# A change to a kernel

A Trainium2 kernel in Tile for eight cores. Each change is traced through the code before it is run; then its result is given, and at the end why.

## The inputs

From the reference program:

~~~python
kernel_name = 'mk_flamingo_gated_d1_seqx_r4_4de3cc'
~~~

The reference program's inputs, by name, type and shape, before any split over the cores:

~~~text
x: bfloat16 [16, 256, 512]
ctx_2048: bfloat16 [16, 256, 512]
g_xattn: bfloat16 [1]
g_ffn: bfloat16 [1]
L0_xattn_Wh: bfloat16 [4, 128, 128]
L0_xattn_wg_w: bfloat16 [512, 512]
L0_xattn_wo_w: bfloat16 [512, 512]
L0_xattn_gn_gamma: bfloat16 [512]
L0_xattn_gn_beta: bfloat16 [512]
L0_ffn_gate_w: bfloat16 [8, 512]
L0_ffn_expert_gate: bfloat16 [8, 352, 512]
L0_ffn_expert_up: bfloat16 [8, 352, 512]
L0_ffn_expert_down: bfloat16 [8, 512, 352]
L0_ffn_shared_gate: bfloat16 [704, 512]
L0_ffn_shared_up: bfloat16 [704, 512]
L0_ffn_shared_down: bfloat16 [512, 704]
~~~

## The kernel

This version passes the check below.

~~~python
import numpy as np
import concourse.bass as bass
from concourse import mybir
F32 = mybir.dt.float32
BF = mybir.dt.bfloat16
ACT = mybir.ActivationFunctionType
OP = mybir.AluOpType
AX = ("core_a", "core_b", "hbm")
X = mybir.AxisListType.X
GROUPS = [list(range(8))]
C = 112
ET = mybir.EngineType
def input_shard_spec():
    return {"x": (None, AX, None)}
def _decay_table():
    H, S = 4, 256
    gam = 1.0 - 2.0 ** (-5.0 - np.arange(H, dtype=np.float64))
    idx = np.arange(S, dtype=np.float64)
    expo = idx[None, :] - idx[:, None]
    D = np.where(expo[None] <= 0, gam[:, None, None] ** np.minimum(expo, 0)[None], 0.0)
    D = D / np.sqrt(D.sum(axis=-1))[:, None, :] / np.sqrt(128.0)
    t = D.reshape(H, 8, 32, 2, 128).transpose(1, 4, 0, 3, 2)
    return np.ascontiguousarray(t.reshape(8, 128, H * 2 * 32)).astype(np.float32)
def _consts():
    c = np.zeros((128, 128 * 3 + C), np.float32)
    c[:, 0:128] = np.eye(128)
    c[:, 128:256] = np.triu(np.ones((128, 128)), 1)
    c[:, 256:384] = 1.0
    c[:, 384:] = np.arange(C)[None, :]
    return c
def kernel(tc, ins, outs):
    nc = tc.nc
    out = outs[0]
    x = ins["x"].rearrange("b s d -> (b s) d")
    ctx = ins["ctx_2048"].rearrange("b s d -> (b s) d")
    eg = ins["L0_ffn_expert_gate"].rearrange("e i h -> (e i) h")
    eu = ins["L0_ffn_expert_up"].rearrange("e i h -> (e i) h")
    ed = ins["L0_ffn_expert_down"].rearrange("e h i -> (e h) i")
    table = nc.inline_tensor(_decay_table(), name="decay_table")
    consts_d = nc.inline_tensor(_consts(), name="small_consts")
    pid = nc.gpsimd.partition_id()
    with tc.sbuf_pool(name="cst", bufs=1) as cst, tc.sbuf_pool(name="wts", bufs=1) as wts, \
            tc.sbuf_pool(name="pha", bufs=1) as pa, tc.psum_pool(name="ps", bufs=2) as ps:
        cons = cst.tile([128, 384 + C], BF, name="cons")
        ident, tri, ones, iota = cons[:, 0:128], cons[:, 128:256], cons[:, 256:384], cons[:, 384:384 + C]
        g2b = cst.tile([128, 2], BF, name="g2b")
        tg = cst.tile([128, 2], F32, name="tg")
        gnv = cst.tile([8, 128], BF, name="gnv")
        gb = cst.tile([128, 8], F32, name="gb")
        gamf, betf = gb[:, 0:4], gb[:, 4:8]
        ones512 = cst.tile([128, 128], BF, name="ones512")
        nc.vector.memset(ones512[:], 1.0 / 512)
        mhalf = cst.tile([128, 4], F32, name="mhalf")
        gw = cst.tile([8, 512], BF, name="gw")
        gwT = cst.tile([128, 4, 8], BF, name="gwT")
        x1 = cst.tile([128, 4, 512], F32, name="x1")
        hT = cst.tile([128, 4, 512], BF, name="hT")
        wgT_p = [wts.tile([128, 4, 704], BF, name=f"wge{e}") for e in range(4)]
        wuT_p = [wts.tile([128, 4, 704], BF, name=f"wue{e}") for e in range(4)]
        wdT_p = [wts.tile([128, 3, 1024], BF, name=f"wde{e}") for e in range(4)]
        wgT_e = [wgT_p[e // 2][:, :, (e % 2) * 352:(e % 2 + 1) * 352] for e in range(8)]
        wuT_e = [wuT_p[e // 2][:, :, (e % 2) * 352:(e % 2 + 1) * 352] for e in range(8)]
        wdT_e = [wdT_p[e // 2][:, :, (e % 2) * 512:(e % 2 + 1) * 512] for e in range(8)]
        wgT_s = wts.tile([128, 4, 704], BF, name="wgs")
        wuT_s = wts.tile([128, 4, 704], BF, name="wus")
        wdT_s = wts.tile([128, 6, 512], BF, name="wds")
        def mi(dt=F32, shape=(128, 512)):
            return ps.tile(list(shape), dt, name="mi", tag="mi", bufs=2)
        xs = pa.tile([128, 4, 512], BF, name="xs")
        Wh = pa.tile([128, 4, 128], BF, name="Wh")
        wg = pa.tile([128, 4, 512], BF, name="wg", tag="wg")
        wo = pa.tile([128, 4, 512], BF, name="wo")
        mask = pa.tile([128, 256], F32, name="mask")
        V = pa.tile([128, 32, 512], BF, name="V", tag="V")
        pct_cm = tc.sbuf_pool(name="pct", bufs=1)
        pct = pct_cm.__enter__()
        pieces = [2, 4, 4, 4, 2]
        cT, owner = [], []
        for i, n in enumerate(pieces):
            t = pct.tile([128, 4, n * 256], BF, name=f"cT{i}")
            cT.append(t)
            owner += [(t, k * 256) for k in range(n)]
        def load_ct(i):
            r0 = sum(pieces[:i]) * 256
            nc.sync.dma_start_transpose(out=cT[i][:], in_=ctx[r0:r0 + pieces[i] * 256, :])
        nc.sync.dma_start(out=xs[:, 0:2, :], in_=x[0:256, :].rearrange("(j p) d -> p j d", p=128))
        nc.sync.dma_start(out=xs[:, 2:4, :], in_=x[256:512, :].rearrange("(j p) d -> p j d", p=128))
        nc.gpsimd.dma_start(out=cons[:], in_=consts_d[:, :])
        nc.sync.dma_start(out=Wh[:], in_=ins["L0_xattn_Wh"].rearrange("h d e -> d h e"))
        load_ct(0)
        nc.gpsimd.dma_start(out=mask[:], in_=table[bass.ds(pid, 1), :, :].rearrange("o p f -> (o p) f"))
        load_ct(1)
        load_ct(2)
        nc.sync.dma_start(out=wg[:], in_=ins["L0_xattn_wg_w"].rearrange("(k p) j -> p k j", p=128))
        load_ct(3)
        load_ct(4)
        nc.sync.dma_start(out=wo[:], in_=ins["L0_xattn_wo_w"].rearrange("(k p) j -> p k j", p=128))
        nc.sync.dma_start_transpose(out=wgT_s[:], in_=ins["L0_ffn_shared_gate"][:, :])
        nc.sync.dma_start_transpose(out=wuT_s[:], in_=ins["L0_ffn_shared_up"][:, :])
        nc.sync.dma_start_transpose(out=wdT_s[:, 0:5, :], in_=ins["L0_ffn_shared_down"][:, 0:640])
        nc.sync.dma_start_transpose(out=wdT_s[:, 5:6, :], in_=ins["L0_ffn_shared_down"][:, 576:704])
        for e in range(4):
            nc.sync.dma_start_transpose(out=wgT_p[e][:], in_=eg[e * 704:(e + 1) * 704, :])
            nc.sync.dma_start_transpose(out=wuT_p[e][:], in_=eu[e * 704:(e + 1) * 704, :])
            nc.sync.dma_start_transpose(out=wdT_p[e][:, 0:2, :], in_=ed[e * 1024:(e + 1) * 1024, 0:256])
            nc.sync.dma_start_transpose(out=wdT_p[e][:, 2:3, :], in_=ed[e * 1024:(e + 1) * 1024, 224:352])
        sched = tc.manual_schedule(engines={ET.PE, ET.DVE, ET.Activation, ET.Pool})
        sched.__enter__()
        warm = cst.tile([128, 1], F32, name="warm")
        nc.vector.memset(warm[:], 0.0)
        nc.scalar.activation(warm[:], warm[:], ACT.Silu)
        nc.scalar.dma_start(out=gnv[0:4, :], in_=ins["L0_xattn_gn_gamma"].rearrange("(k p) -> k p", p=128))
        nc.scalar.dma_start(out=gnv[4:8, :], in_=ins["L0_xattn_gn_beta"].rearrange("(k p) -> k p", p=128))
        nc.scalar.dma_start(out=gw[:], in_=ins["L0_ffn_gate_w"][:, :])
        nc.scalar.dma_start(out=g2b[:, 0:1], in_=ins["g_xattn"].rearrange("(o n) -> o n", o=1).to_broadcast([128, 1]))
        nc.scalar.dma_start(out=g2b[:, 1:2], in_=ins["g_ffn"].rearrange("(o n) -> o n", o=1).to_broadcast([128, 1]))
        nc.vector.memset(mhalf[:], -0.5)
        nc.vector.memset(ones512[:], 1.0 / 512)
        AT = pa.tile([128, 8, 32], BF, name="AT")
        sc = ps.tile([128, 8, 32], F32, name="sc", tag="y", bufs=1)
        def scores(b):
            t, bo = owner[b]
            for h in range(4):
                for tt in range(2):
                    nc.tensor.matmul(sc[:, h * 2 + tt, :], lhsT=t[:, h, bo + tt * 128: bo + tt * 128 + 128],
                                     rhs=qT[:, h, b * 32:(b + 1) * 32], start=(b == 0 and h == 0 and tt == 0), stop=(b == 15),
                                     skip_group_check=True)
        def values(b, act=False):
            t, bo = owner[b]
            for tt in range(2):
                vp = ps.tile([128, 512], F32, name="vp", tag="vg", bufs=3)
                for h in range(4):
                    nc.tensor.matmul(vp[:, h * 128:(h + 1) * 128], lhsT=t[:, h, bo + tt * 128: bo + tt * 128 + 128],
                                     rhs=Wh[:, h, :], start=True, stop=True)
                (nc.vector.tensor_copy if tt and not act else nc.scalar.copy)(V[:, b * 2 + tt, :], vp[:])
        xl = pa.tile([128, 4, 512], BF, name="xl", tag="xlw")
        xlT = pa.tile([128, 4, 512], BF, name="xlT", tag="xlT")
        st = pa.tile([128, 4, 6], F32, name="st")
        mv = pa.tile([128, 4, 2], F32, name="mv")
        rs = pa.tile([128, 4], F32, name="rs")
        whT = pa.tile([128, 4, 128], BF, name="whT")
        Mh = pa.tile([128, 4, 128], BF, name="Mh")
        qT = pa.tile([128, 4, 512], BF, name="qT", tag="qT")
        tp = mi(BF)
        for h in range(4):
            nc.tensor.transpose(tp[:, h * 128:(h + 1) * 128], Wh[:, h, :], ident)
        nc.scalar.copy(whT[:].rearrange("p h e -> p (h e)"), tp[:])
        mp = mi()
        for h in range(4):
            nc.tensor.matmul(mp[:, h * 128:(h + 1) * 128], lhsT=whT[:, h, :], rhs=whT[:, h, :], start=True, stop=True)
        nc.scalar.copy(Mh[:].rearrange("p h e -> p (h e)"), mp[:])
        for j in range(4):
            nc.vector.bn_stats(st[:, j, :], xs[:, j, :])
            nc.vector.bn_aggr(mv[:, j, :], st[:, j, :])
            if j % 2:
                js = slice(j - 1, j + 1)
                nc.vector.tensor_scalar(rs[:, js], mv[:, js, 1], 1e-5, None, OP.add)
                nc.gpsimd.tensor_tensor(rs[:, js], rs[:, js], mhalf[:, js], OP.pow)
        for j in range(4):
            nc.vector.tensor_scalar(xl[:, j, :], xs[:, j, :], mv[:, j, 0:1], rs[:, j:j + 1], OP.subtract, OP.mult)
        values(0)
        for h in range(4):
            tp = mi(BF)
            for j in range(4):
                nc.tensor.transpose(tp[:, j * 128:(j + 1) * 128], xl[:, j, h * 128:(h + 1) * 128], ident)
            (nc.vector.tensor_copy if h % 2 else nc.scalar.copy)(xlT[:, h, :], tp[:])
        values(1)
        for h in range(4):
            qp = mi()
            nc.tensor.matmul(qp[:], lhsT=Mh[:, h, :], rhs=xlT[:, h, :], start=True, stop=True)
            (nc.vector.tensor_copy if h % 2 else nc.scalar.copy)(qT[:, h, :], qp[:])
        for b in range(2, 10):
            values(b)
            scores(b - 2)
        nc.scalar.activation(tg[:], g2b[:], ACT.Tanh)
        scores(8)
        scores(9)
        tp = mi(BF, (128, 40))
        nc.tensor.transpose(tp[:, 0:8], gnv[:], cons[0:8, 0:8])
        for k in range(4):
            nc.tensor.transpose(tp[:, 8 + k * 8:16 + k * 8], gw[:, k * 128:(k + 1) * 128], cons[0:8, 0:8])
        nc.vector.tensor_copy(gb[:], tp[:, 0:8])
        nc.vector.tensor_copy(gwT[:].rearrange("p k e -> p (k e)"), tp[:, 8:40])
        wT = pa.tile([128, 4, 512], BF, name="wT", tag="xlw")
        bW = pa.tile([128, 4, 512], BF, name="bW")
        def gate_w(j):
            wp = mi()
            for k in range(4):
                nc.tensor.matmul(wp[:], lhsT=wg[:, k, j * 128:(j + 1) * 128], rhs=xlT[:, k, :], start=(k == 0), stop=(k == 3))
            nc.scalar.activation(wT[:, j, :], wp[:], ACT.Relu)
            nc.vector.tensor_scalar(bW[:, j, :], wT[:, j, :], betf[:, j:j + 1], None, OP.mult)
            nc.vector.tensor_scalar(wT[:, j, :], wT[:, j, :], gamf[:, j:j + 1], None, OP.mult)
        for j in range(4):
            gate_w(j)
        for b in range(10, 14):
            scores(b)
        values(10)
        values(11)
        scores(14)
        scores(15)
        am = pa.tile([128, 256], F32, name="am")
        nc.vector.tensor_tensor(am[:], sc[:].rearrange("p a s -> p (a s)"), mask[:], OP.mult)
        nc.vector.scalar_tensor_tensor(am[:], am[:], -1.0, am[:], OP.mult, OP.max)
        nc.vector.tensor_scalar(AT[:].rearrange("p a s -> p (a s)"), am[:], 1.0, None, OP.max)
        values(12, True)
        values(13, True)
        base = x1
        def base_of(j):
            bp = mi()
            for k in range(4):
                nc.tensor.matmul(bp[:], lhsT=bW[:, k, j * 128:(j + 1) * 128], rhs=wo[:, k, :], start=(k == 0), stop=(k == 3))
            nc.vector.scalar_tensor_tensor(base[:, j, :], bp[:], tg[:, 0:1], xs[:, j, :], OP.mult, OP.add)
        oso = [pa.tile([128, 2, 4, 256], BF, name="oso", tag="xlT"), pa.tile([128, 2, 4, 256], BF, name="oso1")]
        def attend(hf):
            Os = oso[hf][:, 0, :, :]
            for hp in range(2):
                oT = ps.tile([128, 2, 256], F32, name="oT", tag="oa", bufs=2)
                for hi in range(2):
                    h = hp * 2 + hi
                    for b in range(8):
                        for tt in range(2):
                            nc.tensor.matmul(oT[:, hi, b * 32:(b + 1) * 32], lhsT=V[:, (hf * 8 + b) * 2 + tt, h * 128:(h + 1) * 128],
                                             rhs=AT[:, h * 2 + tt, :], start=(tt == 0), stop=(tt == 1))
                (nc.vector.tensor_copy if hp and not hf else nc.scalar.copy)(Os[:, hp * 2:hp * 2 + 2, :], oT[:])
        attend(0)
        base_of(0)
        values(14, True)
        values(15, True)
        pct_cm.__exit__(None, None, None)
        with tc.sbuf_pool(name="pm", bufs=1) as pm:
            hh = pa.tile([128, 4, 512], BF, name="hh", tag="qT")
            G2 = pa.tile([128, 2, 4, 256], BF, name="G2", tag="wg")
            gst = [pm.tile([128, 3, 2], F32, name="gst", bufs=2) for _ in range(2)]
            rs2 = [pm.tile([128, 2], F32, name="rs2", bufs=2) for _ in range(2)]
            st2 = [pm.tile([128, 2, 6], F32, name="st2", bufs=2) for _ in range(2)]
            mv2 = [pm.tile([128, 2, 2], F32, name="mv2", bufs=2) for _ in range(2)]
            def center(hf):
                cs = slice(hf * 256, hf * 256 + 256)
                G, Os, Oq = G2[:, hf, :, :], oso[hf][:, 0, :, :], oso[hf][:, 1, :, :]
                mu = mi(F32, (128, 256))
                for h in range(4):
                    nc.tensor.matmul(mu[:], lhsT=ones512[:], rhs=Os[:, h, :], start=(h == 0), stop=(h == 3))
                for hp in range(2):
                    hs = slice(hp * 2, hp * 2 + 2)
                    nc.vector.tensor_tensor(Os[:, hs, :], Os[:, hs, :], mu[:].rearrange("p (o t) -> p o t", o=1).to_broadcast([128, 2, 256]), OP.subtract)
                    nc.scalar.activation(Oq[:, hs, :], Os[:, hs, :], ACT.Square, scale=1.0 / 64.0)
                for hp in range(2):
                    hs = slice(hp * 2, hp * 2 + 2)
                    nc.vector.tensor_tensor(G[:, hs, :], Os[:, hs, :], wT[:, hs, cs], OP.mult)
            def stats(hf):
                Oq = oso[hf][:, 1, :, :]
                sp = mi(F32, (128, 2))
                for j in range(2):
                    for h in range(4):
                        nc.tensor.matmul(sp[:, j:j + 1], lhsT=Oq[:, h, j * 128:(j + 1) * 128], rhs=ones[:, 0:1],
                                         start=(h == 0), stop=(h == 3))
                g = gst[hf]
                nc.vector.tensor_scalar(g[:, 0, :], sp[:], 4096.0 / 512, 1e-3, OP.mult, OP.add)
                nc.gpsimd.tensor_tensor(g[:, 1, :], g[:, 0, :], mhalf[:, 0:2], OP.pow)
            def project_mm(hf):
                p1s = []
                for j in range(2):
                    p1 = mi() if hf else ps.tile([128, 512], F32, name="p1", tag="vg", bufs=3)
                    for k in range(4):
                        nc.tensor.matmul(p1[:], lhsT=G2[:, hf, k, j * 128:(j + 1) * 128], rhs=wo[:, k, :], start=(k == 0), stop=(k == 3))
                    p1s.append(p1)
                return p1s
            def project_x1(hf, p1s):
                j0 = hf * 2
                nc.vector.tensor_scalar(gst[hf][:, 2, :], gst[hf][:, 1, :], tg[:, 0:1], None, OP.mult)
                for j in range(2):
                    nc.vector.scalar_tensor_tensor(x1[:, j0 + j, :], p1s[j][:], gst[hf][:, 2, j:j + 1], base[:, j0 + j, :], OP.mult, OP.add)
                    nc.vector.bn_stats(st2[hf][:, j, :], x1[:, j0 + j, :])
                    nc.vector.bn_aggr(mv2[hf][:, j, :], st2[hf][:, j, :])
                nc.vector.tensor_scalar(rs2[hf][:], mv2[hf][:, :, 1], 1e-5, None, OP.add)
                nc.gpsimd.tensor_tensor(rs2[hf][:], rs2[hf][:], mhalf[:, 0:2], OP.pow)
            def norm2(hf):
                j0 = hf * 2
                nb = pm.tile([128, 1], F32, name="nb", bufs=2)
                nc.vector.scalar_tensor_tensor(nb[:], mv2[hf][:, 1, 0:1], -1.0, rs2[hf][:, 1:2], OP.mult, OP.mult)
                nc.vector.tensor_scalar(hh[:, j0, :], x1[:, j0, :], mv2[hf][:, 0, 0:1], rs2[hf][:, 0:1], OP.subtract, OP.mult)
                nc.scalar.activation(hh[:, j0 + 1, :], x1[:, j0 + 1, :], ACT.Identity, scale=rs2[hf][:, 1:2], bias=nb[:])
            def transpose_hh(hf):
                j0 = hf * 2
                for j in range(2):
                    tp = mi(BF)
                    for h in range(4):
                        nc.tensor.transpose(tp[:, h * 128:(h + 1) * 128], hh[:, j0 + j, h * 128:(h + 1) * 128], ident)
                    (nc.scalar.copy if j else nc.vector.tensor_copy)(hT[:, :, (j0 + j) * 128:(j0 + j + 1) * 128], tp[:].rearrange("p (h t) -> p h t", h=4))
            cwb = pm.tile([128, 4, 8], BF, name="cwb")
            Ph = [pa.tile([128, 2, 8, C], BF, name="Ph", tag="bW"), None]
            sl = pm.tile([128, 2, 8], F32, name="sl")
            S = {}
            rt = {}
            bc = lambda a: a.to_broadcast([128, 2, 8])
            def logits_mm(hf):
                j0 = hf * 2
                lp = mi(F32, (128, 2, 8))
                for j in range(2):
                    for k in range(4):
                        nc.tensor.matmul(lp[:, j, :], lhsT=hT[:, k, (j0 + j) * 128:(j0 + j + 1) * 128], rhs=gwT[:, k, :], start=(k == 0), stop=(k == 3))
                r = pm.tile([128, 6, 2, 8], F32, name="r", bufs=2)
                lg, tt_, ee, sel, posm, m8 = (r[:, i, :, :] for i in range(6))
                selb = pm.tile([128, 2, 8], BF, name="selb", bufs=2)
                rt[hf] = (lg, tt_, ee, sel, posm, m8, selb)
                nc.vector.tensor_copy(lg, lp[:])
                for j in range(2):
                    nc.vector.max(m8[:, j, :], lg[:, j, :])
                nc.vector.tensor_tensor(sel, lg, bc(m8[:, :, 1:2]), OP.is_ge)
                nc.vector.tensor_copy(selb[:], sel)
                nc.vector.tensor_tensor(lg, lg, bc(m8[:, :, 0:1]), OP.subtract)
                nc.scalar.activation(tt_, lg, ACT.Tanh, scale=0.5)
                nc.vector.tensor_scalar(posm, sel, -1024.0, 1024.0, OP.mult, OP.add)
            def slots(hf):
                lg, tt_, ee, sel, posm, m8, selb = rt[hf]
                pp = mi(F32, (128, 2, 8))
                nc.tensor.matmul(pp[:, 0, :], lhsT=tri, rhs=selb[:, 0, :], start=True, stop=True)
                nc.tensor.matmul(pp[:, 1, :], lhsT=ones, rhs=selb[:, 0, :], start=True, stop=False)
                nc.tensor.matmul(pp[:, 1, :], lhsT=tri, rhs=selb[:, 1, :], start=False, stop=True)
                nc.vector.tensor_tensor(posm, posm, pp[:], OP.add)
                P = Ph[hf]
                for e in range(8):
                    for j in range(2):
                        nc.vector.tensor_scalar(P[:, j, e, :], iota, posm[:, j, e:e + 1], None, OP.is_equal)
            def weights(hf):
                lg, tt_, ee, sel, posm, m8, selb = rt[hf]
                ss = pm.tile([128, 2, 2], F32, name="ss", bufs=2)
                nc.vector.tensor_scalar(ee, tt_, -1.0, 1.0, OP.mult, OP.add)
                nc.vector.tensor_scalar(tt_, tt_, 1.0, None, OP.add)
                nc.vector.reciprocal(ee, ee)
                nc.vector.tensor_tensor(ee, ee, tt_, OP.mult)
                nc.vector.reduce_sum(ss[:, :, 0], ee, axis=X)
                nc.vector.tensor_tensor(ee, ee, sel, OP.mult)
                nc.vector.reduce_sum(ss[:, :, 1], ee, axis=X)
                nc.vector.scalar_tensor_tensor(ss[:, :, 1], ss[:, :, 0], 1e-20, ss[:, :, 1], OP.mult, OP.add)
                nc.vector.reciprocal(ss[:, :, 1], ss[:, :, 1])
                nc.vector.tensor_tensor(cwb[:, hf * 2:hf * 2 + 2, :], ee, bc(ss[:, :, 1:2]), OP.mult)
            def slot_weights(hf):
                wsl = mi(F32, (128, 8))
                for e in range(8):
                    for j in range(2):
                        nc.tensor.matmul(wsl[0:C, e:e + 1], lhsT=Ph[hf][:, j, e, :], rhs=cwb[:, hf * 2 + j, e:e + 1], start=(j == 0), stop=(j == 1))
                nc.vector.tensor_copy(sl[0:C, hf, :], wsl[0:C, :])
            def scatter_mat(hf, q):
                s4 = pm.tile([128, 4, 256], BF, name="S", bufs=4)
                tp = mi(BF, (128, 4, 256))
                for e in range(4):
                    for j in range(2):
                        nc.tensor.transpose(tp[0:C, e, j * 128:(j + 1) * 128], Ph[hf][:, j, q * 4 + e, :], ident)
                nc.scalar.copy(s4[0:C, :, :], tp[0:C, :, :])
                S[hf, q] = s4
            ob = [pm.tile([128, 2, 512], BF, name=f"ob{i}") for i in range(2)]
            ev = pa.tile([128, 2, 8, 1024], BF, name="ev", tag="V")
            acc = {}
            I0S = [0, 128, 256, 384, 512, 576]
            def shared_m(a, m, hf, c0, n):
                gu = ps.tile([128, 512], F32, name="gu", tag="vg", bufs=3)
                for half, w in ((0, wgT_s), (1, wuT_s)):
                    for k in range(4):
                        nc.tensor.matmul(gu[:, half * 256 + c0:half * 256 + c0 + n], lhsT=w[:, k, I0S[m]:I0S[m] + 128],
                                         rhs=hT[:, k, hf * 256 + c0:hf * 256 + c0 + n], start=(k == 0), stop=(k == 3))
                s = pm.tile([128, 256], BF, name="s", bufs=2)
                nc.scalar.activation(s[:, 0:n], gu[:, c0:c0 + n], ACT.Silu)
                nc.vector.tensor_tensor(a[:, m, c0:c0 + n], s[:, 0:n], gu[:, 256 + c0:256 + c0 + n], OP.mult)
            def shared_down(a, j, dst, start, stop):
                for m in range(6):
                    n = 64 if m == 4 else 128
                    nc.tensor.matmul(dst[:], lhsT=a[0:n, m, j * 128:(j + 1) * 128], rhs=wdT_s[0:n, m, :], start=start and m == 0, stop=stop and m == 5)
            def new_acc(hf):
                acc[hf] = [ps.tile([128, 512], F32, name="acc", tag="oa", bufs=2) for _ in range(2)]
            xes, gus, aes, yes = {}, {}, {}, {}
            def r_gather(hf, e):
                xp = mi(F32, (128, 4 * C))
                for c in range(4):
                    for j in range(2):
                        nc.tensor.matmul(xp[:, c * C:(c + 1) * C], lhsT=hh[:, hf * 2 + j, c * 128:(c + 1) * 128],
                                         rhs=Ph[hf][:, j, e, :], start=(j == 0), stop=(j == 1))
                xe = pm.tile([128, 4, C], BF, name="xe", bufs=2)
                nc.vector.tensor_copy(xe[:].rearrange("p c n -> p (c n)"), xp[:])
                xes[hf, e] = xe
            def r_gateup(hf, e):
                xe = xes.pop((hf, e))
                gp, up = (ps.tile([128, 3 * C], F32, name="gu", tag="vg", bufs=3) for _ in range(2))
                s = pm.tile([128, 3 * C], BF, name="se", bufs=2)
                ae = pm.tile([128, 3 * C], BF, name="ae", bufs=2)
                for p_, w in ((gp, wgT_e[e]), (up, wuT_e[e])):
                    for m, i0 in enumerate([0, 128, 224]):
                        for k in range(4):
                            nc.tensor.matmul(p_[:, m * C:(m + 1) * C], lhsT=w[:, k, i0:i0 + 128], rhs=xe[:, k, :], start=(k == 0), stop=(k == 3))
                    if p_ is gp:
                        nc.scalar.activation(s[:], gp[:], ACT.Silu)
                nc.vector.tensor_tensor(ae[:], s[:], up[:], OP.mult)
                aes[hf, e] = ae
            def r_down(hf, e):
                ae = aes.pop((hf, e))
                yp = ps.tile([128, 512], F32, name="yp", tag="y", bufs=1)
                for m in range(3):
                    n = 96 if m == 1 else 128
                    nc.tensor.matmul(yp[0:C, :], lhsT=ae[0:n, m * C:(m + 1) * C], rhs=wdT_e[e][0:n, m, :], start=(m == 0), stop=(m == 2))
                ye = pm.tile([128, 512], BF, name="ye", bufs=2)
                nc.scalar.activation(ye[0:C, :], yp[0:C, :], ACT.Copy, scale=sl[0:C, hf, e:e + 1])
                yes[hf, e] = ye
            def r_scatter(hf, e, start, stop):
                ye = yes.pop((hf, e))
                for j in range(2):
                    nc.tensor.matmul(acc[hf][j][:], lhsT=S[hf, e // 4][0:C, e % 4, j * 128:(j + 1) * 128], rhs=ye[0:C, :],
                                     start=start, stop=stop)
            def finish_tile(hf, j):
                nc.vector.scalar_tensor_tensor(ob[hf][:, j, :], acc[hf][j][:], tg[:, 1:2], x1[:, hf * 2 + j, :], OP.mult, OP.add)
            def emit(cc, hf):
                inc = cc.remote_dma_broadcast_einops(ev[:, hf, :, :], ob[hf][:].rearrange("p j d -> p (j d)"),
                                                     remote_sem=cc.sems[hf], repeat="R p f -> S p R f")
                cc.wait_inc(cc.sems[hf], inc, acquire=[ev[:, hf, :, :]])
                for j in range(2):
                    for b4 in range(4):
                        b = (hf * 2 + j) * 4 + b4
                        nc.sync.dma_start(out=out[b, :, :].rearrange("(r s) d -> s r d", r=8),
                                          in_=ev[b4 * 32:(b4 + 1) * 32, hf, :, j * 512:(j + 1) * 512])
            center(0)
            base_of(1)
            stats(0)
            p1 = project_mm(0)
            attend(1)
            project_x1(0, p1)
            base_of(2)
            base_of(3)
            norm2(0)
            transpose_hh(0)
            logits_mm(0)
            a0 = pm.tile([128, 6, 256], BF, name="a", bufs=2)
            shared_m(a0, 0, 0, 0, 256)
            slots(0)
            shared_m(a0, 1, 0, 0, 256)
            shared_m(a0, 2, 0, 0, 256)
            weights(0)
            shared_m(a0, 3, 0, 0, 256)
            scatter_mat(0, 0)
            shared_m(a0, 4, 0, 0, 256)
            slot_weights(0)
            shared_m(a0, 5, 0, 0, 256)
            r_gather(0, 0)
            new_acc(0)
            shared_down(a0, 0, acc[0][0], True, False)
            scatter_mat(0, 1)
            r_gather(0, 1)
            shared_down(a0, 1, acc[0][1], True, False)
            r_gateup(0, 0)
            a1 = pm.tile([128, 6, 256], BF, name="a", bufs=2)
            Ph[1] = pm.tile([128, 2, 8, C], BF, name="P1", tag="P")
            seq = [(hf, e) for hf in range(2) for e in range(8)]
            n = len(seq)
            with tc.collective(replica_groups=GROUPS, shared_outs=[ev[:]], sems=2) as cc:
                for i in range(n + 1):
                    if i + 2 < n:
                        r_gather(*seq[i + 2])
                    if i + 1 < n:
                        r_gateup(*seq[i + 1])
                    if i < n:
                        r_down(*seq[i])
                    if i >= 1:
                        hf, e = seq[i - 1]
                        if (hf, e) == (1, 0):
                            new_acc(1)
                        r_scatter(hf, e, start=(hf == 1 and e == 0), stop=(hf == 0 and e == 7))
                        if (hf, e) == (0, 7):
                            for j in range(2):
                                finish_tile(0, j)
                            emit(cc, 0)
                    if i == 0:
                        center(1)
                    elif i == 1:
                        stats(1)
                        project_x1(1, project_mm(1))
                    elif i == 2:
                        norm2(1)
                        transpose_hh(1)
                        logits_mm(1)
                    elif i == 3:
                        slots(1)
                        weights(1)
                    elif i == 4:
                        slot_weights(1)
                        scatter_mat(1, 0)
                    elif i == 5:
                        scatter_mat(1, 1)
                for j in range(2):
                    for m in range(6):
                        shared_m(a1, m, 1, j * 128, 128)
                    if j:
                        shared_down(a1, 0, acc[1][0], False, True)
                        finish_tile(1, 0)
                shared_down(a1, 1, acc[1][1], False, True)
                finish_tile(1, 1)
                emit(cc, 1)
                sched.__exit__(None, None, None)
~~~

## The check

Each version is built for the chip and then run in the instruction-level simulator with its race detector on. The run must end, and the outputs must be finite and agree with the reference within bounds. A version can fail by a data race, a semaphore race, a deadlock, NaN or inf, wrong values, a read of memory that it has not written, or a refusal by the build. The simulator fills memory that was never written with NaN and refuses most reads of bytes that still belong to an earlier tile. Tile gives a tile its slot at its first write; tiles of one tag take their slots in the order in which the code first writes them, while other ready work may be reordered; a deadlock over slots is found when the kernel is built.

## Change 1, to the kernel above

~~~diff
--- before.py
+++ after.py
@@ -188,29 +188,27 @@
             for k in range(4):
                 nc.tensor.matmul(wp[:], lhsT=wg[:, k, j * 128:(j + 1) * 128], rhs=xlT[:, k, :], start=(k == 0), stop=(k == 3))
             nc.scalar.activation(wT[:, j, :], wp[:], ACT.Relu)
-            nc.vector.tensor_scalar(bW[:, j, :], wT[:, j, :], betf[:, j:j + 1], None, OP.mult)
+            nc.gpsimd.tensor_scalar(bW[:, j, :], wT[:, j, :], betf[:, j:j + 1], None, OP.mult)
             nc.vector.tensor_scalar(wT[:, j, :], wT[:, j, :], gamf[:, j:j + 1], None, OP.mult)
-        for j in range(4):
-            gate_w(j)
+        gate_w(0)
+        gate_w(1)
         for b in range(10, 14):
             scores(b)
-        values(10)
-        values(11)
         scores(14)
         scores(15)
         am = pa.tile([128, 256], F32, name="am")
         nc.vector.tensor_tensor(am[:], sc[:].rearrange("p a s -> p (a s)"), mask[:], OP.mult)
         nc.vector.scalar_tensor_tensor(am[:], am[:], -1.0, am[:], OP.mult, OP.max)
         nc.vector.tensor_scalar(AT[:].rearrange("p a s -> p (a s)"), am[:], 1.0, None, OP.max)
-        values(12, True)
-        values(13, True)
+        values(10, True)
+        values(11, True)
         base = x1
         def base_of(j):
             bp = mi()
             for k in range(4):
                 nc.tensor.matmul(bp[:], lhsT=bW[:, k, j * 128:(j + 1) * 128], rhs=wo[:, k, :], start=(k == 0), stop=(k == 3))
             nc.vector.scalar_tensor_tensor(base[:, j, :], bp[:], tg[:, 0:1], xs[:, j, :], OP.mult, OP.add)
-        oso = [pa.tile([128, 2, 4, 256], BF, name="oso", tag="xlT"), pa.tile([128, 2, 4, 256], BF, name="oso1")]
+        oso = [pa.tile([128, 2, 4, 256], BF, name="oso", tag="qT"), pa.tile([128, 2, 4, 256], BF, name="oso1")]
         def attend(hf):
             Os = oso[hf][:, 0, :, :]
             for hp in range(2):
@@ -222,71 +220,72 @@
                             nc.tensor.matmul(oT[:, hi, b * 32:(b + 1) * 32], lhsT=V[:, (hf * 8 + b) * 2 + tt, h * 128:(h + 1) * 128],
                                              rhs=AT[:, h * 2 + tt, :], start=(tt == 0), stop=(tt == 1))
                 (nc.vector.tensor_copy if hp and not hf else nc.scalar.copy)(Os[:, hp * 2:hp * 2 + 2, :], oT[:])
+        G2 = pa.tile([128, 2, 4, 256], BF, name="G2", tag="wg")
+        def center(hf):
+            Os, Oq = oso[hf][:, 0, :, :], oso[hf][:, 1, :, :]
+            mu = mi(F32, (128, 256))
+            for h in range(4):
+                nc.tensor.matmul(mu[:], lhsT=ones512[:], rhs=Os[:, h, :], start=(h == 0), stop=(h == 3))
+            for hp in range(2):
+                hs = slice(hp * 2, hp * 2 + 2)
+                nc.vector.tensor_tensor(Os[:, hs, :], Os[:, hs, :], mu[:].rearrange("p (o t) -> p o t", o=1).to_broadcast([128, 2, 256]), OP.subtract)
+                nc.scalar.activation(Oq[:, hs, :], Os[:, hs, :], ACT.Square, scale=1.0 / 64.0)
+        def center_g(hf):
+            cs = slice(hf * 256, hf * 256 + 256)
+            for hp in range(2):
+                hs = slice(hp * 2, hp * 2 + 2)
+                nc.vector.tensor_tensor(G2[:, hf, hs, :], oso[hf][:, 0, hs, :], wT[:, hs, cs], OP.mult)
+        gst = [pa.tile([128, 3, 2], F32, name=f"gst{i}") for i in range(2)]
+        rs2 = [pa.tile([128, 2], F32, name=f"rs2{i}") for i in range(2)]
+        st2 = [pa.tile([128, 2, 6], F32, name=f"st2{i}") for i in range(2)]
+        mv2 = [pa.tile([128, 2, 2], F32, name=f"mv2{i}") for i in range(2)]
+        def stats(hf):
+            Oq = oso[hf][:, 1, :, :]
+            sp = mi(F32, (128, 2))
+            for j in range(2):
+                for h in range(4):
+                    nc.tensor.matmul(sp[:, j:j + 1], lhsT=Oq[:, h, j * 128:(j + 1) * 128], rhs=ones[:, 0:1],
+                                     start=(h == 0), stop=(h == 3))
+            g = gst[hf]
+            nc.vector.tensor_scalar(g[:, 0, :], sp[:], 4096.0 / 512, 1e-3, OP.mult, OP.add)
+            nc.gpsimd.tensor_tensor(g[:, 1, :], g[:, 0, :], mhalf[:, 0:2], OP.pow)
+        def project(hf, j):
+            p1 = mi() if hf else ps.tile([128, 512], F32, name="p1", tag="vg", bufs=3)
+            for k in range(4):
+                nc.tensor.matmul(p1[:], lhsT=G2[:, hf, k, j * 128:(j + 1) * 128], rhs=wo[:, k, :], start=(k == 0), stop=(k == 3))
+            return p1
+        def residual(hf, j, p1):
+            jj = hf * 2 + j
+            if j == 0:
+                nc.vector.tensor_scalar(gst[hf][:, 2, :], gst[hf][:, 1, :], tg[:, 0:1], None, OP.mult)
+            nc.vector.scalar_tensor_tensor(x1[:, jj, :], p1[:], gst[hf][:, 2, j:j + 1], base[:, jj, :], OP.mult, OP.add)
+            nc.vector.bn_stats(st2[hf][:, j, :], x1[:, jj, :])
+            nc.vector.bn_aggr(mv2[hf][:, j, :], st2[hf][:, j, :])
+            nc.vector.tensor_scalar(rs2[hf][:, j:j + 1], mv2[hf][:, j, 1:2], 1e-5, None, OP.add)
+            nc.gpsimd.tensor_tensor(rs2[hf][:, j:j + 1], rs2[hf][:, j:j + 1], mhalf[:, 0:1], OP.pow)
         attend(0)
+        gate_w(2)
+        center(0)
+        gate_w(3)
+        center_g(0)
         base_of(0)
-        values(14, True)
-        values(15, True)
+        base_of(1)
+        stats(0)
+        p1 = [project(0, 0), project(0, 1)]
+        for b in range(12, 16):
+            values(b, True)
         pct_cm.__exit__(None, None, None)
         with tc.sbuf_pool(name="pm", bufs=1) as pm:
-            hh = pa.tile([128, 4, 512], BF, name="hh", tag="qT")
-            G2 = pa.tile([128, 2, 4, 256], BF, name="G2", tag="wg")
-            gst = [pm.tile([128, 3, 2], F32, name="gst", bufs=2) for _ in range(2)]
-            rs2 = [pm.tile([128, 2], F32, name="rs2", bufs=2) for _ in range(2)]
-            st2 = [pm.tile([128, 2, 6], F32, name="st2", bufs=2) for _ in range(2)]
-            mv2 = [pm.tile([128, 2, 2], F32, name="mv2", bufs=2) for _ in range(2)]
-            def center(hf):
-                cs = slice(hf * 256, hf * 256 + 256)
-                G, Os, Oq = G2[:, hf, :, :], oso[hf][:, 0, :, :], oso[hf][:, 1, :, :]
-                mu = mi(F32, (128, 256))
+            hh = pa.tile([128, 4, 512], BF, name="hh", tag="xlT")
+            def norm2(hf, j):
+                jj = hf * 2 + j
+                nc.vector.tensor_scalar(hh[:, jj, :], x1[:, jj, :], mv2[hf][:, j, 0:1], rs2[hf][:, j:j + 1], OP.subtract, OP.mult)
+            def transpose_hh(hf, j):
+                jj = hf * 2 + j
+                tp = mi(BF)
                 for h in range(4):
-                    nc.tensor.matmul(mu[:], lhsT=ones512[:], rhs=Os[:, h, :], start=(h == 0), stop=(h == 3))
-                for hp in range(2):
-                    hs = slice(hp * 2, hp * 2 + 2)
-                    nc.vector.tensor_tensor(Os[:, hs, :], Os[:, hs, :], mu[:].rearrange("p (o t) -> p o t", o=1).to_broadcast([128, 2, 256]), OP.subtract)
-                    nc.scalar.activation(Oq[:, hs, :], Os[:, hs, :], ACT.Square, scale=1.0 / 64.0)
-                for hp in range(2):
-                    hs = slice(hp * 2, hp * 2 + 2)
-                    nc.vector.tensor_tensor(G[:, hs, :], Os[:, hs, :], wT[:, hs, cs], OP.mult)
-            def stats(hf):
-                Oq = oso[hf][:, 1, :, :]
-                sp = mi(F32, (128, 2))
-                for j in range(2):
-                    for h in range(4):
-                        nc.tensor.matmul(sp[:, j:j + 1], lhsT=Oq[:, h, j * 128:(j + 1) * 128], rhs=ones[:, 0:1],
-                                         start=(h == 0), stop=(h == 3))
-                g = gst[hf]
-                nc.vector.tensor_scalar(g[:, 0, :], sp[:], 4096.0 / 512, 1e-3, OP.mult, OP.add)
-                nc.gpsimd.tensor_tensor(g[:, 1, :], g[:, 0, :], mhalf[:, 0:2], OP.pow)
-            def project_mm(hf):
-                p1s = []
-                for j in range(2):
-                    p1 = mi() if hf else ps.tile([128, 512], F32, name="p1", tag="vg", bufs=3)
-                    for k in range(4):
-                        nc.tensor.matmul(p1[:], lhsT=G2[:, hf, k, j * 128:(j + 1) * 128], rhs=wo[:, k, :], start=(k == 0), stop=(k == 3))
-                    p1s.append(p1)
-                return p1s
-            def project_x1(hf, p1s):
-                j0 = hf * 2
-                nc.vector.tensor_scalar(gst[hf][:, 2, :], gst[hf][:, 1, :], tg[:, 0:1], None, OP.mult)
-                for j in range(2):
-                    nc.vector.scalar_tensor_tensor(x1[:, j0 + j, :], p1s[j][:], gst[hf][:, 2, j:j + 1], base[:, j0 + j, :], OP.mult, OP.add)
-                    nc.vector.bn_stats(st2[hf][:, j, :], x1[:, j0 + j, :])
-                    nc.vector.bn_aggr(mv2[hf][:, j, :], st2[hf][:, j, :])
-                nc.vector.tensor_scalar(rs2[hf][:], mv2[hf][:, :, 1], 1e-5, None, OP.add)
-                nc.gpsimd.tensor_tensor(rs2[hf][:], rs2[hf][:], mhalf[:, 0:2], OP.pow)
-            def norm2(hf):
-                j0 = hf * 2
-                nb = pm.tile([128, 1], F32, name="nb", bufs=2)
-                nc.vector.scalar_tensor_tensor(nb[:], mv2[hf][:, 1, 0:1], -1.0, rs2[hf][:, 1:2], OP.mult, OP.mult)
-                nc.vector.tensor_scalar(hh[:, j0, :], x1[:, j0, :], mv2[hf][:, 0, 0:1], rs2[hf][:, 0:1], OP.subtract, OP.mult)
-                nc.scalar.activation(hh[:, j0 + 1, :], x1[:, j0 + 1, :], ACT.Identity, scale=rs2[hf][:, 1:2], bias=nb[:])
-            def transpose_hh(hf):
-                j0 = hf * 2
-                for j in range(2):
-                    tp = mi(BF)
-                    for h in range(4):
-                        nc.tensor.transpose(tp[:, h * 128:(h + 1) * 128], hh[:, j0 + j, h * 128:(h + 1) * 128], ident)
-                    (nc.scalar.copy if j else nc.vector.tensor_copy)(hT[:, :, (j0 + j) * 128:(j0 + j + 1) * 128], tp[:].rearrange("p (h t) -> p h t", h=4))
+                    nc.tensor.transpose(tp[:, h * 128:(h + 1) * 128], hh[:, jj, h * 128:(h + 1) * 128], ident)
+                (nc.vector.tensor_copy if j else nc.scalar.copy)(hT[:, :, jj * 128:(jj + 1) * 128], tp[:].rearrange("p (h t) -> p h t", h=4))
             cwb = pm.tile([128, 4, 8], BF, name="cwb")
             Ph = [pa.tile([128, 2, 8, C], BF, name="Ph", tag="bW"), None]
             sl = pm.tile([128, 2, 8], F32, name="sl")
@@ -321,7 +320,7 @@
                 P = Ph[hf]
                 for e in range(8):
                     for j in range(2):
-                        nc.vector.tensor_scalar(P[:, j, e, :], iota, posm[:, j, e:e + 1], None, OP.is_equal)
+                        (nc.gpsimd if hf or e % 2 else nc.vector).tensor_scalar(P[:, j, e, :], iota, posm[:, j, e:e + 1], None, OP.is_equal)
             def weights(hf):
                 lg, tt_, ee, sel, posm, m8, selb = rt[hf]
                 ss = pm.tile([128, 2, 2], F32, name="ss", bufs=2)
@@ -416,16 +415,15 @@
                         b = (hf * 2 + j) * 4 + b4
                         nc.sync.dma_start(out=out[b, :, :].rearrange("(r s) d -> s r d", r=8),
                                           in_=ev[b4 * 32:(b4 + 1) * 32, hf, :, j * 512:(j + 1) * 512])
-            center(0)
-            base_of(1)
-            stats(0)
-            p1 = project_mm(0)
+            residual(0, 0, p1[0])
             attend(1)
-            project_x1(0, p1)
+            residual(0, 1, p1[1])
+            norm2(0, 0)
             base_of(2)
+            transpose_hh(0, 0)
             base_of(3)
-            norm2(0)
-            transpose_hh(0)
+            norm2(0, 1)
+            transpose_hh(0, 1)
             logits_mm(0)
             a0 = pm.tile([128, 6, 256], BF, name="a", bufs=2)
             shared_m(a0, 0, 0, 0, 256)
@@ -434,9 +432,11 @@
             shared_m(a0, 2, 0, 0, 256)
             weights(0)
             shared_m(a0, 3, 0, 0, 256)
+            slot_weights(0)
+            shared_m(a0, 4, 0, 0, 256)
             scatter_mat(0, 0)
-            shared_m(a0, 4, 0, 0, 256)
-            slot_weights(0)
+            center(1)
+            center_g(1)
             shared_m(a0, 5, 0, 0, 256)
             r_gather(0, 0)
             new_acc(0)
@@ -467,21 +467,24 @@
                                 finish_tile(0, j)
                             emit(cc, 0)
                     if i == 0:
-                        center(1)
+                        stats(1)
+                        residual(1, 0, project(1, 0))
                     elif i == 1:
-                        stats(1)
-                        project_x1(1, project_mm(1))
+                        residual(1, 1, project(1, 1))
+                        norm2(1, 0)
                     elif i == 2:
-                        norm2(1)
-                        transpose_hh(1)
+                        norm2(1, 1)
+                        transpose_hh(1, 0)
+                    elif i == 3:
+                        transpose_hh(1, 1)
                         logits_mm(1)
-                    elif i == 3:
+                    elif i == 4:
                         slots(1)
                         weights(1)
-                    elif i == 4:
+                    elif i == 6:
                         slot_weights(1)
                         scatter_mat(1, 0)
-                    elif i == 5:
+                    elif i == 7:
                         scatter_mat(1, 1)
                 for j in range(2):
                     for m in range(6):
~~~

### Trace

1. Hunks in order.
 - `gate_w`: the `bW` multiply moves to `nc.gpsimd`. `gate_w(2)` and `gate_w(3)` move behind `attend(0)`. `values(10)` and `values(11)` move behind the scores with `act=True`; `values(12)` and `values(13)` move later.
 - `oso[0]` takes tag `qT` instead of `xlT`.
 - `center` splits into `center` and `center_g`. `G2`, `gst`, `rs2`, `st2`, `mv2` are now made in `pa` before `pct` ends. `project`, `residual`, `norm2`, `transpose_hh` become per-tile; `nb` is gone.
 - New order before `pm`: attend(0), gate_w(2), center(0), gate_w(3), center_g(0), base_of(0), base_of(1), stats(0), two `p1` on tag `vg`, then values 12 to 15.
 - `hh` takes tag `xlT` instead of `qT`.
 - `slots`: one-hot compares go partly to `nc.gpsimd`.
 - Tail before the loop: residual, norm and transpose interleave; `slot_weights(0)` comes earlier; `center(1)` and `center_g(1)` come before the loop.
 - Loop: half-1 work spreads over i = 0 to 4, 6, 7.

2. Tag `qT`: does `oso[0]` overwrite live queries? The last read of `qT` is `scores(15)`; `attend(0)` then writes `Os` first. First writes on the tag are qT, then oso. Both are 4·512·2 = 4096 B and 2·4·256·2 = 4096 B. Closed by `scores(15)` standing before `attend(0)`.

3. Tag `xlT`: its readers are the query matmuls and `rhs=xlT[:, k, :]` in each `gate_w`. The last is now `gate_w(3)`. `hh` is first written in `norm2(0, 0)`, after it. Had `oso` kept this tag, `attend(0)` would have needed the slot before `gate_w(2)` read it; it no longer does.

4. Tag `wg`: `G2` is first written by `center_g(0)`, behind `gate_w(3)`, the last reader of `wg`. Tag `xlw`: `xl` is last read by the transposes, far before `gate_w(0)` writes `wT`. Tag `bW`: `base_of(3)` is the last reader, and `slots(0)`, which writes `Ph[0]`, follows it; 2·8·112·2 = 3584 B fits.

5. Is everything written before its reader? `center_g(0)` reads `wT[:, 0:4, 0:256]`, all four j, after all four `gate_w`. `base_of(0)` contracts `bW` over k = 0..3, likewise after. `attend(0)` reads `V` for b 0..7, rows 0 to 15: written in the first value loop. `attend(1)` reads b 8..15; b 10, 11 and then 12..15 are written ahead of it. `AT` is complete before `attend(0)`. `residual(0, j)` reads base 0 and 1, both written; base 2 and 3 are written before the loop's `residual(1, j)`.

6. In-place hazard in `gate_w`: Pool reads `wT[:, j, :]` while Vector next overwrites it with the gamma product. Is this write-after-read ordered? It crosses engines, and Tile tracks dependencies per tile and issues the waits. `betf` sits in `gb`, SBUF, fp32, so Pool touches no PSUM. `center_g` on Vector reads the final `wT`.

7. Pool legality in `slots`: `iota` (bf16 0..111, exact), `posm` (fp32 SBUF pointer) and `P` are all SBUF. The add with PSUM `pp` stays on Vector. `rs2` pow is [128,1] against `mhalf[:, 0:1]`, both SBUF. The Trainium skill's GPSIMD page warns that consecutive Pool instructions are unordered across cores when partitions differ; each pow and compare uses the same partition in and out, and none reads another Pool output at shifted partitions.

8. Tag `vg`, three slots: `p1` holds two while values 12..15 write eight `vp` tiles. Can this lock? From a free pool, the third slot serves all eight, each freed by a Scalar copy. If slots instead rotate, `vp(12,1)` waits for `p1[0]`, freed by `residual(0, 0)` on Vector. The Vector stream between is empty, since values 12..15 copy with `act=True`. `residual(0, 0)` needs `gst[0][:, 1]` (Pool, after `stats(0)`), `tg` and base 0, none behind the stalled matmul. `residual(0, 1)` follows on Vector, for `attend(1)` copies only on Scalar. So no cycle arises either way.

9. Tag `mi`, two slots: wp2, mu, wp3, then base_of(0). wp3 needs wp2 released by Relu on Scalar and the multiplies read `wT`, not wp2. mu is released by the two subtracts. Scalar order is Relu(2), Square, Square, Relu(3): Square needs the subtracts, which need mu, issued before wp3. Closed. Within the loop each `project(1, j)` is consumed by its `residual` at once.

10. Loop, first trip i = 0: gather (0,2), gateup (0,1), down (0,0), then `stats(1)` reads `Oq` squared by `center(1)` before the loop; `project(1, 0)` reads `G2[:, 1]`, written by `center_g(1)`. `sl[:, 0]` exists from `slot_weights(0)`, which stands after `weights(0)` and `slots(0)`.
 Trips 1 to 4: residual (1,1) at 1; norm2(1,1) at 2; transpose (1,1) then logits at 3; slots and weights at 4.
 Trip 6: `r_gather(1, 0)` runs first, reading `Ph[1]` from trip 4 and `hh` 2 and 3. `slot_weights(1)` follows; its reader `r_down(1, 0)` is at i = 8. `S[1,0]` at 6 is read at i = 9 and `S[1,1]` at 7 at i = 13.
 Last trip i = 16 scatters (1,7). `emit(cc, 0)` at i = 8 is unchanged, and `ev` on tag `V` follows `attend(1)`.

11. Tag `oa`: the two `oT` of `attend(1)` are copied by Scalar before `new_acc(0)` is written. `center(1)` uses `mi`, so it takes no `oa` slot.

12. Arithmetic: `rs2` is now formed per column with the same epsilon and power. `norm2` uses subtract then mult for both tiles, equal to the removed Identity with bias −mean·rs. Both pointer scalars are fp32. Dropping `nb` leaves no stray reader.

13. Space: `pa` gains 2·(24+8+48+16) = 192 B before padding. Roughly 14.9 kB in `cst`, 87040 in `wts`, 71.3 kB in `pa` and 32768 in `pct` make about 206.1 kB against about 212,800 B. `pm` loses the same small tiles and stays near 30.6 kB, under the `pct` share.

14. Weighing: no step reaches a failure. The riskiest places are the two `p1` tiles held across eight `vp` tiles, closed by the empty Vector stream and `act=True`, and Pool reading `wT` before the in-place write, closed by tile dependency tracking. Some doubt remains on the builder's handling of the held slots. A pass is expected.

Verdict before the run: it passes the check (chance of passing: 83 in 100).

### Result

The version passed the check.

## Why change 1 passed

A near version deadlocked:

~~~text
concourse.bass_interp.DeadlockException: Deadlock detected!
Tile oso_570 (needed by I-614, InstTensorCopy from kernel.py::222) is waiting for a slot of tag 'xlT' of pool 'pha' (bufs=1); all of that tag's slots are held by xlT_196.
If the tiles on a line above must be live at the same time, raise bufs= for their tag or give some of them another tag.
Core 0, ins I-654, InstActivation from kernel.py::190 deadlocked waiting for instruction I-614, InstTensorCopy from kernel.py::222 to start in instruction I-654
Core 0, ins I-655, InstTensorScalarPtr from kernel.py::191 deadlocked waiting for instruction I-654, InstActivation from kernel.py::190 to complete in instruction I-655
[cut]
~~~

From that version to this one:

~~~diff
--- before.py
+++ after.py
@@ -209,5 +209,5 @@
                 nc.tensor.matmul(bp[:], lhsT=bW[:, k, j * 128:(j + 1) * 128], rhs=wo[:, k, :], start=(k == 0), stop=(k == 3))
             nc.vector.scalar_tensor_tensor(base[:, j, :], bp[:], tg[:, 0:1], xs[:, j, :], OP.mult, OP.add)
-        oso = [pa.tile([128, 2, 4, 256], BF, name="oso", tag="xlT"), pa.tile([128, 2, 4, 256], BF, name="oso1")]
+        oso = [pa.tile([128, 2, 4, 256], BF, name="oso", tag="qT"), pa.tile([128, 2, 4, 256], BF, name="oso1")]
         def attend(hf):
             Os = oso[hf][:, 0, :, :]
@@ -277,5 +277,5 @@
         pct_cm.__exit__(None, None, None)
         with tc.sbuf_pool(name="pm", bufs=1) as pm:
-            hh = pa.tile([128, 4, 512], BF, name="hh", tag="qT")
+            hh = pa.tile([128, 4, 512], BF, name="hh", tag="xlT")
             def norm2(hf, j):
                 jj = hf * 2 + j
~~~

The place that could most easily have broken is the slot that `attend(0)` needs. The change moves `gate_w(2)` and `gate_w(3)` behind `attend(0)`, and both still read `rhs=xlT[:, k, :]`. The tile that `attend(0)` writes first, `oso[0]`, is in this version declared with `tag="qT"`. The last reader of `qT` is `scores(15)`, which stands before `attend(0)`, so that slot can be freed. `hh` takes `tag="xlT"` and is first written in `norm2(0, 0)`, behind `gate_w(3)`, the last reader of `xlT`.

The near version differs only in swapping these two tags. Its message says that `oso_570` waits for tag `xlT` (bufs=1), held by `xlT_196`, at an InstTensorCopy of line 222, the copy into `Os` in `attend(0)`. The first write of `oso[0]` is the copy with `hp` 0, which the code gives to `nc.scalar.copy`. The Relu activation I-654 of a `gate_w` waits for that copy I-614 to start. The release of `xlT_196` needs the matmuls of the later `gate_w` calls. The matmuls of `gate_w(3)` stand on TensorE behind those of `center(0)`, which read `Os`, and `Os` is not written while the copy is blocked, so the slot is never released. The Relu I-654 stands behind the same copy in the Scalar order. The rule that follows: a one-slot tag must be released by readers that do not stand behind the new tile's first write in a fixed engine order or through what they wait for.

On a chip. No chip run of this version is shown, and a pass in the simulator leaves that open.

The trace in hindsight. The forecast was right. Steps 2 and 3 decided it, and step 3 named the near version's fault before its message was shown.
Step 5 is false in "written in the first value loop" for b 0 and 1: `values(0)` and `values(1)` stand before that loop, which covers b 2 to 9; its conclusion holds. Step 9 is incomplete, not false: its list stops at `base_of(0)` and leaves out `base_of(1)` and `sp` of `stats(0)`, which also take `mi` slots before the `pm` pool.
Step 10 counts correctly: the scatter at trip i takes seq[i − 1], and (1, 4) is index 12, so `S[1,1]` is first read at i = 13.
The pass settles the doubt of step 14 over the two held `p1` tiles of step 8. Step 13 is slightly low: its 71.3 kB for `pa` leaves out the 192 B it has just added, so `pa` is about 71.5 kB and the total about 206.3 kB, still under about 212,800 B.

To carry over. When readers of a tile on a one-slot tag are moved later in the code, check that the next tile of that tag is first written behind the last moved reader.
